# A change to a kernel

A Trainium2 kernel in raw Bass. Each change is traced through the code before it is run; then its result is given, and at the end why.

## The inputs

From the reference program:

~~~python
kernel_name = 'mk_decoder_preln_d1_seqx_r8_c8e0a4'
~~~

The reference program's inputs, by name, type and shape:

~~~text
x: float32 [32, 128, 128]
ctx_768: float32 [32, 128, 96]
L0_attn_Wh: float32 [128, 128]
L0_attn_bh: float32 [128]
L0_attn_Wq: float32 [128, 128]
L0_attn_bq: float32 [128]
L0_attn_Wk: float32 [128, 128]
L0_attn_bk: float32 [128]
L0_attn_Wv: float32 [128, 128]
L0_attn_bv: float32 [128]
L0_attn_beta: float32 [128]
L0_attn_ln_w: float32 [128]
L0_attn_ln_b: float32 [128]
L0_attn_Wo: float32 [128, 128]
L0_attn_bo: float32 [128]
L0_xattn_Wq: float32 [128, 1024]
L0_xattn_Wk: float32 [96, 1024]
L0_xattn_Wv: float32 [96, 1024]
L0_xattn_Wo: float32 [1024, 128]
L0_xattn_bo: float32 [128]
L0_ffn_gate_w: float32 [128, 8]
L0_ffn_sh_gate: float32 [128, 256]
L0_ffn_sh_up: float32 [128, 256]
L0_ffn_sh_down: float32 [256, 128]
L0_ffn_rt_gate: float32 [8, 128, 256]
L0_ffn_rt_up: float32 [8, 128, 256]
L0_ffn_rt_down: float32 [8, 256, 128]
~~~

## The kernel

This version passes the check below. Parts that the changes do not touch are left out, as marked.

~~~python
import itertools
from contextlib import ExitStack
import concourse.bass as bass
from concourse import mybir
F32 = mybir.dt.float32
F32R = mybir.dt.float32r
BF16 = mybir.dt.bfloat16
I32 = mybir.dt.int32
ALU = mybir.AluOpType
ACT = mybir.ActivationFunctionType
AX = mybir.AxisListType
P = 128
class Ring:
    def __init__(self, banks, ready, emptied):
        self.banks, self.ready, self.emptied = banks, ready, emptied
        self.order, self.engine, self.nth, self.index = [], [], [], {}
        self.claimed = 0
    def add(self, name, engine):
        self.index[name] = len(self.order)
        self.nth.append(self.engine.count(engine) + 1)
        self.order.append(name)
        self.engine.append(engine)
    def bank(self, name):
        return self.banks[self.index[name] % len(self.banks)]
    def made(self, name):
        return self.ready, self.index[name] + 1
    def freed(self, name):
        k = self.index[name]
        return self.emptied[self.engine[k]], self.nth[k]
    def tenant(self, name):
        k = self.index[name]
        assert k == self.claimed, (name, self.order[self.claimed])
        self.claimed += 1
        return self.order[k - len(self.banks)] if k >= len(self.banks) else None
# ... lines 35 to 37 left out
def decoder_layer(nc, x, ctx_in, Wh, bh, Wq, bq, Wk, bk, Wv, bv, beta, ln_w, ln_b, Wo, bo,
                  XWq, XWk, XWv, XWo, Xbo, gate_w, sh_gate, sh_up, sh_down, rt_gate, rt_up, rt_down,
                  r_scratch, routed, out):
    B, S, D = x.shape
    DE = ctx_in.shape[2]
    INNER = XWq.shape[1]
    DH = 64
    XH = INNER // DH
    AH = 16
    E, _, I = rt_gate.shape
    GB = 4
    NG = B // GB
    NC = 4
    NK = INNER // P
# ... lines 52 to 62 left out
    with ctx:
        def sb(name, shape, dt=F32):
            return ctx.enter_context(nc.sbuf_tensor(name, shape, dt))
        def sem(name):
            return ctx.enter_context(nc.semaphore(name))
# ... lines 68 to 70 left out
        wq_hi = sb("wq_hi", [P, D], F32R)
        wq_lo = sb("wq_lo", [P, D], F32R)
        wkvh_hi = sb("wkvh_hi", [P, 3 * D], F32R)
        wkvh_lo = sb("wkvh_lo", [P, 3 * D], F32R)
        wo = sb("wo", [P, D])
        bq_col = sb("bq_col", [P, 1])
# ... lines 77 to 90 left out
        ctx_nat = sb("ctx_nat", [P, GB, DE])
        ctxT_hi = sb("ctxT_hi", [DE, 2, GB * S], F32R)
        ctxT_lo = sb("ctxT_lo", [DE, 2, GB * S], F32R)
        xn2T_hi = sb("xn2T_hi", [P, 2, GB * S], F32R)
        xn2T_lo = sb("xn2T_lo", [P, 2, GB * S], F32R)
        x1b = sb("x1b", [P, 2, GB, D])
        xn = sb("xn", [P, GB, D])
        xnT_hi = sb("xnT_hi", [P, GB * S], F32R)
        xnT_lo = sb("xnT_lo", [P, GB * S], F32R)
        qsT = sb("qsT", [P, GB * S])
        kvm = sb("kvm", [P, GB, KVW])
        rden1 = sb("rden1", [P, GB, AH])
        x1 = sb("x1", [P, GB, D])
# ... lines 104 to 107 left out
        qT = sb("qT", [P, 2, NK, 2 * S])
# ... lines 109 to 113 left out
        mneg = sb("mneg", [P, 2, XH])
        den = sb("den", [P, 2, XH])
        rden = sb("rden", [P, 2, XH])
        gate = sb("gate", [P, E])
        sh_gu_hi = sb("sh_gu_hi", [P, 2 * I], F32R)
        sh_gu_lo = sb("sh_gu_lo", [P, 2 * I], F32R)
        sh_dn = sb("sh_dn", [P, I // P, D])
        before = sb("before", [P, P], BF16)
# ... lines 122 to 124 left out
        x2 = sb("x2", [P, 2, GB, D])
# ... lines 126 to 129 left out
        h3 = sb("h3", [P, GB, D])
        h3T = sb("h3T", [P, GB * S])
        h3T_hi = sb("h3T_hi", [P, GB * S], F32R)
        h3T_lo = sb("h3T_lo", [P, GB * S], F32R)
# ... lines 134 to 137 left out
        score = sb("score", [P, 2, GB])
        act3 = sb("act3", [P, I // P, GB * S])
        rank = sb("rank", [P, GB, E])
# ... lines 141 to 152 left out
        part = sb("part", [1, E, E])
        tiles_to = sb("tiles_to", [1, E])
        taken = sb("taken", [1, E + 1])
        first = sb("first", [1, E + 1])
# ... lines 157 to 165 left out
        xin, hkv, attn, hw, hb = [s1_work[:, a:b] for a, b in zip(ends, ends[1:])]
        xin = xin.rearrange("p (a b n) -> p a b n", a=2, b=GB)
        hkv, attn, hw, hb = [v.rearrange("p (b n) -> p b n", b=GB) for v in (hkv, attn, hw, hb)]
        rt_gu = s1_work[:, 0:E * 2 * I]
        x1n = xn
        gT = qsT
# ... lines 172 to 184 left out
        bank = [ctx.enter_context(nc.psum_tensor(f"bank{i}", [P, 512], F32)) for i in range(8)]
# ... lines 186 to 201 left out
        xT_hi = sem("xT_high_part")
        h3_hi = sem("ffn_input_high_part")
# ... lines 204 to 210 left out
        hi_in = [sem("ctxT_high_part"), sem("x1T_high_part")]
# ... lines 212 to 217 left out
        exp_done = sem("exp_done")
# ... lines 219 to 243 left out
        act_done = sem("activation_done")
# ... lines 245 to 262 stand in the diff
        POOL_S1 = {(0, 0): "rstd of x", (0, 1): "normalise x", (1, 1): "gate terms",
                   (1, 3): "rstd of attention", (2, 3): "rstd of x1", (3, 0): "normalise x1",
                   (3, 3): "residual"}
        PE_F = {(1, 3): "turn h", (2, 0): "logits", (2, 2): "rank", (2, 1): "gate and up 0",
                (5, 0): "gate and up 1", (5, 1): "down"}
        ACT_F = {(1, 3): "copy h^T", (2, 0): "score", (2, 1): "tanh 0", (5, 0): "tanh 1"}
        DVE_F = {(1, 1): "normalise", (1, 3): "h^T low", (2, 0): "route", (2, 2): "rows", (2, 1): "activate 0",
                 (5, 0): "activate 1", (5, 1): "shared"}
# ... lines 271 to 279 left out
        MOVED.update({
# ... lines 281 to 285 left out
                 (1, "project second pair"): (-1, 1), (1, "second pair"): (-1, 1)})
        def steps_at(table_, starts, n, b):
            return [(g, step) for g, a in enumerate(starts) for (slot, beat), step in table_.items()
# ... lines 289 to 309 stand in the diff
            early = [("k", pair, i) for pair, i in EARLY_K.get((n, b), ())]
            part = "k" if n % 2 else "q"
            pair = (n + 3) // 2 if n % 2 else (n + 2) // 2
            return early + [(part, pair, b)] * ((2 if part == "k" else 0) <= pair < B // 2)
        def v_of(n, b):
            if (n, b) == (-4, 1):
                return [(0, 0), (0, 1)]
            return [(n + 1, b // 2)] * (b % 2 and 0 < n + 1 < B)
        def qk_engine(part, pair, i):
# ... lines 319 to 325 stand in the diff
                for m, half in v_of(n, b):
# ... lines 327 to 358 stand in the diff
            def load_x(g):
# ... lines 360 to 382 left out
            sp.dma_start(gate[:], gate_w).then_inc(wm_in, 16)
            sp.dma_start(rawgu[:, 0:I], sh_gate).then_inc(wm_in, 16)
            sp.dma_start(rawgu[:, I:], sh_up).then_inc(wm_in, 16)
            sp.dma_start(sh_dn[:], sh_down.rearrange("(k p) n -> p k n", p=P)).then_inc(wm_in, 16)
# ... lines 387 to 398 stand in the diff
            sp.dma_start(gu_v[:, :, I:], rt_up.rearrange("e h i -> h e i")).then_inc(wr_in, 16)
            sp.wait_ge(s_ready, 4 * (B - 2))
# ... lines 401 to 422 left out
        def _(pool):
# ... lines 424 to 426 left out
            def normalise(dst, src, k, c, g):
                pool.wait_ge(rstd_in[k], g + 1)
                nc.gpsimd.tensor_tensor(dst, src, spread(mv[:, k, :, 0], 2, D), ALU.subtract).then_inc(centred[c], 1)
                pool.wait_ge(centred[c], g)
                nc.gpsimd.tensor_tensor(dst, dst, spread(rstd[:, k], 2, D), ALU.mult).then_inc(normed[k], 1)
            def s1(g, step):
# ... lines 433 to 444 stand in the diff
# ... lines 445 to 452 left out
            def ffn(g, step):
                if step == "rstd":
                    pool.wait_ge(x2_in, g + 1)
                    nc.gpsimd.tensor_tensor(rstd3[:], var3[:], neg_half[:], ALU.pow).then_inc(rstd3_in, 1)
                if step == "record":
                    if g >= 2:
                        pool.wait_ge(routed_in[g % 2], 16 * GB * (g // 2))
                    pool.wait_ge(score_in, g + 1)
                    nc.gpsimd.tensor_tensor(record[:, g % 2, :, 0:D], h3[:], spread(score[:, 1], 2, D), ALU.mult)\
                        .then_inc(rec_h, 1)
                    nc.gpsimd.iota(record[:, g % 2, :, 2 * D].bitcast(I32), [[S, GB]], base=GB * S * g,
                                   channel_multiplier=1).then_inc(rec_t, 1)
                if step.startswith("scatter"):
                    pool.wait_ge(rows_in, g + 1)
                    pool.wait_ge(rec_x, g + 1)
                    pool.wait_ge(rec_h, g + 1)
                    pool.wait_ge(rec_t, g + 1)
                    b = int(step[-1])
                    pool.indirect_dma_start(
                        routed, bass.IndirectOffsetOnAxis(ap=row_i[:, g % 2, b:b + 1], axis=0),
                        record[:, g % 2, b, :], None).then_inc(routed_in[g % 2], 16)
# ... lines 474 to 547 left out
        def _(dve):
# ... lines 549 to 567 left out
            def made(ring, name):
                dve.wait_ge(*ring.made(name))
                return ring.bank(name)
            def s1(g, step):
                if step == "stats of x":
                    dve.wait_ge(x_in[g % 2], 16 * (g // 2 + 1))
                    stats_of(0, xin[:, g % 2])
                    if g == 0:
# ... lines 576 to 578 left out
                        nc.vector.tensor_tensor(wkvh_lo[:], rawkvh, wkvh_hi[:].bitcast(F32), ALU.subtract)
# ... lines 580 to 606 stand in the diff
                        for j in range(2):
                            last = nc.vector.tensor_tensor(
# ... lines 609 to 616 stand in the diff
# ... lines 617 to 622 left out
                if step == "gating, second half":
                    dve.wait_ge(rstd_in[1], g + 1)
                    for b in range(GB):
                        last = nc.vector.scalar_tensor_tensor(out=attn[:, b, :], in0=attn[:, b, :],
                                                              scalar=rstd[:, 1, b:b + 1], in1=hb[:, b, :],
# ... lines 628 to 642 stand in the diff
                    stats_of(2, x1)
                    if g == 0:
# ... lines 645 to 660 stand in the diff
                        last = nc.vector.tensor_scalar(h3[:, b, :], x2[:, g % 2, b, :], mv3[:, g % 2, b, 0:1],
# ... lines 662 to 719 stand in the diff
                cols = slice(8 * j, 8 * j + 8)
                nc.vector.reciprocal(rden[:, m % 2, cols], den[:, m % 2, cols]).then_inc(rec_done, 1)
# ... lines 722 to 791 left out
            for n in range(FIRST, B):
                for b in range(NC):
                    if b == 0 and live(n):
                        reciprocal(n, 1)
                    if (n, b) == (B - 1, 0):
# ... lines 797 to 811 stand in the diff
                        dve.wait_ge(w_hi, 1)
                        nc.vector.tensor_tensor(xwk_lo[:], rawk, xwk_hi[:].bitcast(F32), ALU.subtract)\
# ... lines 814 to 827 left out
                    for g, step in steps_at(DVE_S1, S1_AT, n, b):
                        if g == 0 and step == "first pair":
                            dve.wait_ge(consts, CONSTS_BIAS)
                        if g == 0 and step == "mask":
# ... lines 832 to 843 stand in the diff
                if j >= 3:
                    dve.wait_ge(dn_ready, j - 2)
                nc.vector.scalar_tensor_tensor(out=act4[:, j % 3], in0=tanh4[:, j % 2], scalar=1.0, in1=ps[:, 0:I],
                                               op0=ALU.add, op1=ALU.mult).then_inc(act_half, 1)
# ... lines 848 to 857 left out
            for j in range(TILES + 3):
# ... lines 859 to 866 left out
                if j in TABLE_STEPS:
                    if j == TABLE_STEPS[0]:
                        dve.wait_ge(*r2.freed((NG - 1, "k")))
                    second_table(TABLE_STEPS.index(j))
        @block.scalar
        def _(act):
            def made(ring, name):
                act.wait_ge(*ring.made(name))
# ... lines 875 to 911 stand in the diff
                nc.scalar.copy(probT[:, m % 2, c * 512:(c + 1) * 512], made(r1, ("T", m, c))[:])\
                    .then_inc(r1.emptied["act"], 1)
            def empty_PV(m, j):
                nc.scalar.copy(oT[:, m % 2, j * 512:(j + 1) * 512], made(r1, ("PV", m, j))[:])\
                    .then_inc(r1.emptied["act"], 1)
# ... lines 917 to 936 left out
            nc.scalar.copy(wq_hi[:], rawq1).then_inc(w1_hi, 1)
            for n in range(FIRST, B):
                for b in range(NC):
                    if (n, b) == (-1, 2):
                        act.wait_ge(wm_in, 16 * 4)
# ... lines 942 to 947 stand in the diff
                        if m == 0:
                            empty_v(m, half)
                    for piece in qk_of(n, b):
# ... lines 951 to 957 stand in the diff
                        empty_PV(n - 1, 1)
                    for g, step in steps_at(ACT_S1, S1_AT, n, b):
# ... lines 960 to 1003 left out
        def _(pe):
            def claim(ring, name):
                tenant = ring.tenant(name)
                if tenant is not None:
                    pe.wait_ge(*ring.freed(tenant))
                return ring.bank(name)
            def product3(ps, w_hi_, w_lo_, t_hi, t_lo):
# ... lines 1011 to 1089 stand in the diff
                    for b in range(1, GB):
                        for c in range(b):
                            last = pe.matmul(ps[:, b * E:(b + 1) * E], ones16[:], onehot[:, c, :],
                                             start=False, stop=(b == GB - 1 and c == b - 1))
# ... lines 1094 to 1108 stand in the diff
                    pe.wait_ge(*r1.freed(("q", pair, 2)))
# ... lines 1110 to 1121 stand in the diff
            def turn_probs(m, c):
                ps = claim(r1, ("T", m, c))
                pe.wait_ge(norm_done, NC * m + c + 1)
# ... lines 1125 to 1139 left out
            def out_product(m):
# ... lines 1141 to 1147 left out
                last.then_inc(r1.ready, 1)
            def make_qk(part, pair, i):
                ps = claim(r1, (part, pair, i))
# ... lines 1151 to 1157 stand in the diff
                    w = slice((2 * i + c) * P, (2 * i + c + 1) * P)
# ... lines 1159 to 1165 left out
                last.then_inc(r1.ready, 1)
            def make_v(m, half):
                ps = claim(r1, ("v", m, half))
# ... lines 1169 to 1175 stand in the diff
            def stay_awake(count):
# ... lines 1177 to 1180 left out
            for n in range(FIRST, B):
                for b in range(NC):
                    if (n, b) == (-4, 2):
# ... lines 1184 to 1191 stand in the diff
                        make_qk(*piece)
# ... lines 1193 to 1198 stand in the diff
                    if b == 2 and live(n - 1):
# ... lines 1200 to 1207 left out
            def vacate(name):
                pe.wait_ge(*r1.freed(name))
# ... lines 1210 to 1217 left out
            for j in range(TILES + 3):
                if j == 1:
                    out_product(B - 1)
                if j < TILES:
# ... lines 1222 to 1224 left out
                    pe.transpose(bank[0][:, 0:P], rec[:, j % RING, 0:D], ident[:]).then_inc(ft_ready, 1)
# ... lines 1226 to 1235 stand in the diff
                        pe.wait_ge(act_done, j - 3)
# ... lines 1237 to 1243 left out
                    held[j] = expert_of(j)
# ... lines 1245 to 1250 stand in the diff
                        pe.wait_ge(y_done, j - 4)
# ... lines 1252 to 1284 left out
~~~

## The check

Each version is built for the chip and then run in the instruction-level simulator with its race detector on. The run must end, and the outputs must be finite and agree with the reference within bounds. A version can fail by a data race, a semaphore race, a deadlock, NaN or inf, wrong values, a read of memory that it has not written, or a refusal by the build. The simulator fills memory that was never written with NaN and refuses most reads of bytes that still belong to an earlier tile.

## Change 1, to the kernel above

~~~diff
--- before.py
+++ after.py
@@ -245,18 +245,18 @@
         w4_in = sem("tile_weights_copied")
         dn_ready = sem("down_ready")
         y_done = sem("y_done")
-        def score_bank(m, c):
-            return bank[(NC * m + c) % 3]
-        r1 = Ring(bank[3:6], sem("r1_made"), {"act": sem("r1_emptied_act"), "dve": sem("r1_emptied_dve")})
-        r2 = Ring(bank[6:8], sem("r2_made"), {"act": sem("r2_emptied_act"), "dve": sem("r2_emptied_dve")})
+        score_bank = bank[0:NC]
+        r1 = Ring(bank[NC:], sem("r1_made"), {"act": sem("r1_emptied_act"), "dve": sem("r1_emptied_dve"),
+                                             "s1_act": sem("s1_emptied_act"), "s1_dve": sem("s1_emptied_dve"),
+                                             "ffn": sem("ffn_emptied_dve")})
         FIRST, LAST = -7, B
         S1_AT = [FIRST] + [GB * g - 6 for g in range(1, NG)]
         F_AT = [GB * g + GB for g in range(NG - 1)]
         PE_S1 = {(0, 2): "turn x", (0, 3): "project first pair", (1, 0): "project second pair",
                  (1, 1): "project q", (1, 2): "k^T v", (1, 3): "q k^T v", (2, 2): "turn gated",
-                 (2, 0): "turn context", (2, 3): "output", (3, 2): "turn x1"}
+                 (2, 1): "turn context", (2, 3): "output", (3, 2): "turn x1"}
         ACT_S1 = {(0, 2): "copy x^T", (1, 1): "sigmoids", (2, 2): "copy gated^T",
-                  (2, 0): "context high", (3, 2): "x1^T high"}
+                  (2, 1): "context high", (3, 2): "x1^T high"}
         DVE_S1 = {(0, 0): "stats of x", (0, 2): "x^T low", (0, 3): "first pair", (1, 0): "second pair", (1, 2): "mask",
                   (1, 3): "attention", (2, 0): "gating, first half", (2, 1): "gating, second half",
                   (2, 1.5): "context low", (2, 3): "x1", (3, 2): "x1^T low"}
@@ -289,21 +289,21 @@
                     if MOVED.get((g, step), (a + slot, int(beat))) == (n, b)]
         PE_TAIL = {3: ["turn h"], 4: ["logits"], 5: ["gate and up 0"], 6: ["rank"], 7: ["gate and up 1"],
                    9: ["down"]}
-        ACT_TAIL = {3: ["copy h^T"], 4: ["score"], 5: ["tanh 0"], 7: ["tanh 1"]}
+        ACT_TAIL = {3: ["copy h^T"], 5: ["score", "tanh 0"], 7: ["tanh 1"]}
         DVE_TAIL = {2: ["normalise"], 3: ["h^T low"], 4: ["route"], 5: ["activate 0"], 6: ["rows"], 7: ["activate 1"],
                     9: ["shared"]}
         POOL_TAIL = {1: ["rstd"], 6: ["record"], 9: ["scatter 0"], 10: ["scatter 1"], 11: ["scatter 2"],
                      12: ["scatter 3"]}
         TABLE_STEPS = (7, 8, 10)
         END_STEPS = range(8, 8 + E)
-        S1_BANKS = {"turn x": [(0, "dve")], "project first pair": [(1, "dve"), (2, "dve")],
-                    "project second pair": [(3, "dve"), (4, "dve")], "project q": [(5, "act")],
-                    "k^T v": [(6, "dve"), (7, "dve")], "q k^T v": [(8, "dve"), (9, "dve")],
-                    "turn gated": [(10, "act")], "output": [(11, "dve")], "turn context": [(13, "dve")],
-                    "turn x1": [(12, "dve")]}
-        F_BANKS = {"turn h": [("h", "dve")], "logits": [("l", "dve")],
-                   "gate and up 0": [("g0", "dve"), ("u0", "dve")], "rank": [("k", "dve")],
-                   "gate and up 1": [("g1", "dve"), ("u1", "dve")], "down": [("d", "dve")]}
+        S1_BANKS = {"turn x": [(0, "s1_dve")], "project first pair": [(1, "s1_dve"), (2, "s1_dve")],
+                    "project second pair": [(3, "s1_dve"), (4, "s1_dve")], "project q": [(5, "s1_act")],
+                    "k^T v": [(6, "s1_dve"), (7, "s1_dve")], "q k^T v": [(8, "s1_dve"), (9, "s1_dve")],
+                    "turn gated": [(10, "s1_act")], "output": [(11, "s1_dve")], "turn context": [(13, "s1_dve")],
+                    "turn x1": [(12, "s1_dve")]}
+        F_BANKS = {"turn h": [("h", "ffn")], "logits": [("l", "ffn")],
+                   "gate and up 0": [("g0", "ffn"), ("u0", "ffn")], "rank": [("k", "ffn")],
+                   "gate and up 1": [("g1", "ffn"), ("u1", "ffn")], "down": [("d", "ffn")]}
         EARLY_K = {(-6, 3): ((0, 0),), (-5, 0): ((0, 1), (0, 2)), (-5, 1): ((0, 3), (1, 0), (1, 1)), (-5, 3): ((1, 2),),
                    (-4, 1): ((1, 3),)}
         def qk_of(n, b):
@@ -319,7 +319,7 @@
             return "act" if i % 2 or (part == "k" and pair < 2) else "dve"
         def live(m):
             return 0 <= m < B
-        for n in range(FIRST, LAST + 1):
+        for n in range(FIRST, LAST):
             for b in range(NC):
                 if live(n):
                     r1.add(("T", n, b), "act")
@@ -327,32 +327,38 @@
                     r1.add(("v", m, half), "dve" if m else "act")
                 for piece in qk_of(n, b):
                     r1.add(piece, qk_engine(*piece))
+                for g, step in steps_at(PE_F, F_AT, n, b):
+                    if step == "gate and up 1":
+                        for u, engine in F_BANKS[step]:
+                            r1.add((g, u), engine)
                 if b == 0 and live(n - 1):
                     r1.add(("PV", n - 1, 0), "act")
                     r1.add(("PV", n - 1, 1), "act")
                 if b == 2 and live(n - 1):
                     r1.add(("out", n - 1), "dve")
-                for g, step in steps_at(PE_F, F_AT, n, b):
-                    if step == "gate and up 1":
-                        for u, engine in F_BANKS[step]:
-                            r2.add((g, u), engine)
                 for g, step in steps_at(PE_S1, S1_AT, n, b):
                     for u, engine in S1_BANKS[step]:
-                        r2.add((g, u), engine)
+                        r1.add((g, u), engine)
                 for g, step in steps_at(PE_F, F_AT, n, b):
                     if step != "gate and up 1":
                         for u, engine in F_BANKS[step]:
-                            r2.add((g, u), engine)
+                            r1.add((g, u), engine)
+        r1.add(("PV", B - 1, 0), "act")
+        r1.add(("PV", B - 1, 1), "act")
+        r1.add(("out", B - 1), "dve")
+        r2 = Ring([r1.bank(("PV", B - 1, 0)), r1.bank(("PV", B - 1, 1))], sem("r2_made"), {"ffn": sem("r2_emptied_dve")})
         for step in itertools.chain.from_iterable(PE_TAIL.values()):
             for u, engine in F_BANKS[step]:
                 r2.add((NG - 1, u), engine)
+        def ffn_ring(g):
+            return r2 if g == NG - 1 else r1
         CONSTS_FIRST = 3
         CONSTS_BIAS = CONSTS_FIRST + 3
         CONSTS_S1 = CONSTS_BIAS + D // AH
         CONSTS = CONSTS_S1 + 14
         TABLE_1, TAILS, TABLE_2 = 15, 16, 27
-        gu_bank = [bank[2], r1.bank(("PV", B - 1, 0)), r1.bank(("PV", B - 1, 1))]
-        down_bank = [bank[1], r1.bank(("out", B - 1))]
+        gu_bank = score_bank[1:]
+        down_bank = [r1.bank(("T", B - 1, NC - 1)), r1.bank(("out", B - 1))]
         block = ctx.enter_context(nc.Block())
         @block.sync
         def _(sp):
@@ -387,12 +393,12 @@
             sp.wait_ge(consts, CONSTS)
             sp.dma_start(routed[E * REGION:E * REGION + P, :], blank[:]).then_inc(blank_in, 16)
             for g in range(1, NG):
-                sp.wait_ge(*r2.made((g - 1, 13)))
+                sp.wait_ge(*r1.made((g - 1, 13)))
                 load_ctx(g)
                 if g + 1 < NG:
                     sp.wait_ge(x1_in, g)
                     load_x(g + 1)
-            sp.wait_ge(*r2.made((NG - 1, 10)))
+            sp.wait_ge(*r1.made((NG - 1, 10)))
             sp.wait_ge(x1_in, NG)
             gu_v = rt_gu.rearrange("p (e c) -> p e c", e=E)
             sp.dma_start(gu_v[:, :, 0:I], rt_gate.rearrange("e h i -> h e i")).then_inc(wr_in, 16)
@@ -433,12 +439,12 @@
                 if step == "rstd of x":
                     rstd_of(0, g)
                 if step == "normalise x" and g > 0:
-                    pool.wait_ge(*r2.made((g - 1, 12)))
+                    pool.wait_ge(*r1.made((g - 1, 12)))
                     normalise(xn[:], xin[:, g % 2], 0, 0, g)
                 if step == "normalise x1" and g > 0:
                     normalise(x1n[:], x1[:], 2, 1, g)
                 if step == "gate terms":
-                    pool.wait_ge(*r2.freed((g, 4)))
+                    pool.wait_ge(*r1.freed((g, 4)))
                     nc.gpsimd.tensor_tensor(hw[:], hkv[:, :, 0:D], spread(lnw_bc[:], 1, GB), ALU.mult)
                     nc.gpsimd.tensor_tensor(hb[:], hkv[:, :, 0:D], spread(lnb_bc[:], 1, GB), ALU.mult)\
                         .then_inc(gate_in, 1)
@@ -580,27 +586,27 @@
                         nc.vector.tensor_tensor(wq_lo[:], rawq1, wq_hi[:].bitcast(F32), ALU.subtract)\
                             .then_inc(w1_lo, 1)
                 if step == "x^T low":
-                    ps = made(r2, (g, 0))
+                    ps = made(r1, (g, 0))
                     dve.wait_ge(xT_hi, g + 1)
                     nc.vector.tensor_tensor(xnT_lo[:], ps[:], xnT_hi[:].bitcast(F32), ALU.subtract)\
-                        .then_inc(r2.emptied["dve"], 1)
+                        .then_inc(r1.emptied["s1_dve"], 1)
                 if step in ("first pair", "second pair"):
                     for u in ((1, 2) if step == "first pair" else (3, 4)):
-                        ps = made(r2, (g, u))
+                        ps = made(r1, (g, u))
                         if u == 1 and g > 0:
                             dve.wait_ge(gate_in, g)
                         nc.vector.tensor_tensor(hkv[:, u - 1, 0:3 * D], ps[:, 0:3 * D], b_hkv[:], ALU.add)\
-                            .then_inc(r2.emptied["dve"], 1)
+                            .then_inc(r1.emptied["s1_dve"], 1)
                 if step == "mask":
                     for u in (6, 7):
-                        ps = made(r2, (g, u))
+                        ps = made(r1, (g, u))
                         for j in range(2):
                             last = nc.vector.tensor_tensor(kvm[:, 2 * (u - 6) + j, :],
                                                            ps[:, j * KVW:(j + 1) * KVW], head_mask[:], ALU.mult)
-                        last.then_inc(r2.emptied["dve"], 1)
+                        last.then_inc(r1.emptied["s1_dve"], 1)
                 if step == "attention":
                     for u in (8, 9):
-                        ps = made(r2, (g, u))
+                        ps = made(r1, (g, u))
                         v = ps[:, 0:2 * KVW].rearrange("p (b n) -> p b n", n=KVW)
                         b0 = 2 * (u - 8)
                         link(nc.vector.reciprocal(rden1[:, b0:b0 + 2, :], v[:, :, D:KVW]))
@@ -609,8 +615,8 @@
                                 attn[:, b0 + j, :].rearrange("p (m h) -> p m h", h=AH),
                                 v[:, j, 0:D].rearrange("p (m h) -> p m h", h=AH),
                                 spread(rden1[:, b0 + j, :], 1, D // AH), ALU.mult)
-                        last.then_inc(r2.emptied["dve"], 1)
-                    dve.wait_ge(*r2.freed((g, 9)))
+                        last.then_inc(r1.emptied["s1_dve"], 1)
+                    dve.wait_ge(*r1.freed((g, 9)))
                     stats_of(1, attn)
                 if step == "gating, first half":
                     dve.wait_ge(stat_in[1], g + 1)
@@ -628,15 +634,15 @@
                                                               op0=ALU.mult, op1=ALU.add)
                     last.then_inc(normed[1], 1)
                 if step == "x1":
-                    ps = made(r2, (g, 11))
+                    ps = made(r1, (g, 11))
                     if g == 0:
                         dve.wait_ge(wl_in, 16 * 4)
                     else:
                         dve.wait_ge(x1b_in, g)
                     t = ps[:].rearrange("p (b n) -> p b n", n=D)
                     nc.vector.tensor_tensor(x1[:], t, spread(bo_bc[:], 1, GB), ALU.add)\
-                        .then_inc(r2.emptied["dve"], 1)
-                    dve.wait_ge(*r2.freed((g, 11)))
+                        .then_inc(r1.emptied["s1_dve"], 1)
+                    dve.wait_ge(*r1.freed((g, 11)))
                     nc.vector.scalar_tensor_tensor(out=x1[:], in0=x1[:], scalar=0.0, in1=xin[:, g % 2],
                                                    op0=ALU.max, op1=ALU.add).then_inc(x1_in, 1)
                     dve.wait_ge(x1_in, g + 1)
@@ -645,16 +651,17 @@
                         s1(1, "stats of x")
                         normalise_first(x1n, x1, 2)
                 if step == "context low":
-                    ps = made(r2, (g, 13))
+                    ps = made(r1, (g, 13))
                     dve.wait_ge(hi_in[0], g + 1)
                     nc.vector.tensor_tensor(ctxT_lo[:, g % 2], ps[0:DE, :], ctxT_hi[:, g % 2].bitcast(F32),
-                                            ALU.subtract).then_inc(r2.emptied["dve"], 1)
+                                            ALU.subtract).then_inc(r1.emptied["s1_dve"], 1)
                 if step == "x1^T low":
-                    ps = made(r2, (g, 12))
+                    ps = made(r1, (g, 12))
                     dve.wait_ge(hi_in[1], g + 1)
                     nc.vector.tensor_tensor(xn2T_lo[:, g % 2], ps[:], xn2T_hi[:, g % 2].bitcast(F32),
-                                            ALU.subtract).then_inc(r2.emptied["dve"], 1)
+                                            ALU.subtract).then_inc(r1.emptied["s1_dve"], 1)
             def ffn(g, step):
+                ring = ffn_ring(g)
                 if step == "normalise":
                     dve.wait_ge(rstd3_in, g + 1)
                     for b in range(GB):
@@ -662,58 +669,58 @@
                                                        rstd3[:, b:b + 1], ALU.subtract, ALU.mult)
                     last.then_inc(h3_in, 1)
                 if step == "h^T low":
-                    ps = made(r2, (g, "h"))
+                    ps = made(ring, (g, "h"))
                     dve.wait_ge(h3_hi, g + 1)
                     nc.vector.tensor_tensor(h3T_lo[:], ps[:], h3T_hi[:].bitcast(F32), ALU.subtract)\
-                        .then_inc(r2.emptied["dve"], 1)
+                        .then_inc(ring.emptied["ffn"], 1)
                 if step == "route":
-                    ps = made(r2, (g, "l"))
+                    ps = made(ring, (g, "l"))
                     lg = ps[:, 0:GB * E].rearrange("p (b e) -> p b e", e=E)
                     nc.vector.tensor_reduce(top[:], lg, AX.X, ALU.max).then_inc(top_in, 1)
                     dve.wait_ge(top_in, g + 1)
                     nc.vector.tensor_tensor(found[:], lg, spread(top[:], 2, E), ALU.is_equal)\
-                        .then_inc(r2.emptied["dve"], 1)
-                    dve.wait_ge(*r2.freed((g, "l")))
+                        .then_inc(ring.emptied["ffn"], 1)
+                    dve.wait_ge(*ring.freed((g, "l")))
                     link(nc.vector.tensor_tensor(found[:], found[:], expert_m[:], ALU.mult))
                     link(nc.vector.tensor_reduce(pick[:], found[:], AX.X, ALU.min))
                     nc.vector.tensor_tensor(onehot[:], expert_m[:], spread(pick[:], 2, E), ALU.is_equal)\
                         .then_inc(oh_in, 1)
                 if step in ("activate 0", "activate 1"):
                     k = int(step[-1])
-                    gps = r2.bank((g, f"g{k}"))
+                    gps = ring.bank((g, f"g{k}"))
                     dve.wait_ge(tanh_in, 2 * g + k + 1)
                     nc.vector.scalar_tensor_tensor(out=act3[:, k, :], in0=act3[:, k, :], scalar=1.0, in1=gps[:],
-                                                   op0=ALU.add, op1=ALU.mult).then_inc(r2.emptied["dve"], 1)
-                    ups = made(r2, (g, f"u{k}"))
-                    dve.wait_ge(*r2.freed((g, f"g{k}")))
+                                                   op0=ALU.add, op1=ALU.mult).then_inc(ring.emptied["ffn"], 1)
+                    ups = made(ring, (g, f"u{k}"))
+                    dve.wait_ge(*ring.freed((g, f"g{k}")))
                     nc.vector.scalar_tensor_tensor(out=act3[:, k, :], in0=act3[:, k, :], scalar=0.5, in1=ups[:],
-                                                   op0=ALU.mult, op1=ALU.mult).then_inc(r2.emptied["dve"], 1)
+                                                   op0=ALU.mult, op1=ALU.mult).then_inc(ring.emptied["ffn"], 1)
                 if step == "rows":
                     dve.wait_ge(score_t, g + 1)
                     nc.vector.tensor_scalar(score[:, 1, :], score[:, 0, :], 0.5, 0.5, ALU.mult, ALU.add)\
                         .then_inc(score_in, 1)
-                    ps = made(r2, (g, "k"))
+                    ps = made(ring, (g, "k"))
                     link(nc.vector.tensor_tensor(rank[:], ps[:, 0:GB * E].rearrange("p (b e) -> p b e", e=E),
                                                  spread(next_row[:], 1, GB), ALU.add))
                     nc.vector.tensor_tensor(next_row[:], ps[:, GB * E:GB * E + E], next_row[:], ALU.add)\
-                        .then_inc(r2.emptied["dve"], 1)
+                        .then_inc(ring.emptied["ffn"], 1)
                     link(nc.vector.tensor_tensor(rank[:], rank[:], onehot[:], ALU.mult))
                     link(nc.vector.tensor_reduce(row_f[:], rank[:], AX.X, ALU.add))
                     if g >= 2:
                         dve.wait_ge(routed_in[g % 2], 16 * GB * (g // 2))
                     nc.vector.tensor_copy(row_i[:, g % 2, :], row_f[:]).then_inc(rows_in, 1)
                 if step == "shared":
-                    ps = made(r2, (g, "d"))
+                    ps = made(ring, (g, "d"))
                     if g >= 2:
                         dve.wait_ge(routed_in[g % 2], 16 * GB * (g // 2))
                     nc.vector.tensor_tensor(record[:, g % 2, :, D:2 * D], ps[:].rearrange("p (b n) -> p b n", n=D),
-                                            x2[:, g % 2], ALU.add).then_inc(r2.emptied["dve"], 1)
-                    dve.wait_ge(*r2.freed((g, "d")))
+                                            x2[:, g % 2], ALU.add).then_inc(ring.emptied["ffn"], 1)
+                    dve.wait_ge(*ring.freed((g, "d")))
                     dve.sem_inc(rec_x, 1)
             def row_max(m, c):
                 dve.wait_ge(s_ready, NC * m + c + 1)
                 nc.vector.tensor_reduce(mneg[:, m % 2, c * NC:(c + 1) * NC],
-                                        score_bank(m, c)[:].rearrange("p (h k) -> p h k", k=S), AX.X, ALU.max,
+                                        score_bank[c][:].rearrange("p (h k) -> p h k", k=S), AX.X, ALU.max,
                                         negate=True).then_inc(max_done, 1)
             def reciprocal(m, j):
                 dve.wait_ge(exp_done, NC * m + 2 * j + 2)
@@ -797,15 +804,21 @@
                         fill_first_table()
                     if b == 2 and live(n + 1):
                         reciprocal(n + 1, 0)
-                    if b % 2 == 0 and live(n + 1):
-                        row_max(n + 1, b)
-                        row_max(n + 1, b + 1)
+                    if b == 2 and live(n + 1):
+                        row_max(n + 1, 2)
+                        row_max(n + 1, 3)
                     for m, half in v_of(n, b):
                         if m > 0:
                             empty_v(m, half)
                     for piece in qk_of(n, b):
                         if qk_engine(*piece) == "dve":
                             empty_qk(*piece)
+                    for g, step in steps_at(DVE_F, F_AT, n, b):
+                        if step == "activate 1":
+                            ffn(g, step)
+                    if b == 0 and live(n + 1):
+                        row_max(n + 1, 0)
+                        row_max(n + 1, 1)
                     if b == 2 and live(n - 1):
                         residual(n - 1)
                     if (n, b) == (FIRST + 1, 1):
@@ -832,12 +845,13 @@
                             dve.wait_ge(consts, CONSTS_S1)
                         s1(g, step)
                     if (n, b) == (B - 2, 0):
-                        dve.wait_ge(*r2.freed((NG - 2, "k")))
+                        dve.wait_ge(*r1.freed((NG - 2, "k")))
                         first_table()
                     for g, step in steps_at(DVE_F, F_AT, n, b):
                         if g == 0 and step == "route":
                             dve.wait_ge(consts, CONSTS)
-                        ffn(g, step)
+                        if step != "activate 1":
+                            ffn(g, step)
             def activate(j):
                 dve.wait_ge(gu_tanh, j + 1)
                 ps = gu_bank[j % 3]
@@ -875,37 +889,38 @@
                 return ring.bank(name)
             def s1(g, step):
                 if step == "copy x^T":
-                    nc.scalar.copy(xnT_hi[:], made(r2, (g, 0))[:]).then_inc(xT_hi, 1)
+                    nc.scalar.copy(xnT_hi[:], made(r1, (g, 0))[:]).then_inc(xT_hi, 1)
                 if step == "sigmoids":
-                    act.wait_ge(*r2.freed((g, 4)))
+                    act.wait_ge(*r1.freed((g, 4)))
                     nc.scalar.activation(hkv[:, :, D:2 * D], hkv[:, :, D:2 * D], ACT.Sigmoid).then_inc(k_sig, 1)
-                    ps = made(r2, (g, 5))
+                    ps = made(r1, (g, 5))
                     if g == 0:
                         act.wait_ge(bq_in, 16)
-                    nc.scalar.activation(qsT[:], ps[:], ACT.Sigmoid, bias=bq_col[:]).then_inc(r2.emptied["act"], 1)
+                    nc.scalar.activation(qsT[:], ps[:], ACT.Sigmoid, bias=bq_col[:]).then_inc(r1.emptied["s1_act"], 1)
                 if step == "copy gated^T":
-                    nc.scalar.copy(gT[:], made(r2, (g, 10))[:]).then_inc(r2.emptied["act"], 1)
+                    nc.scalar.copy(gT[:], made(r1, (g, 10))[:]).then_inc(r1.emptied["s1_act"], 1)
                 if step == "context high":
-                    nc.scalar.copy(ctxT_hi[:, g % 2], made(r2, (g, 13))[0:DE, :]).then_inc(hi_in[0], 1)
+                    nc.scalar.copy(ctxT_hi[:, g % 2], made(r1, (g, 13))[0:DE, :]).then_inc(hi_in[0], 1)
                 if step == "x1^T high":
-                    nc.scalar.copy(xn2T_hi[:, g % 2], made(r2, (g, 12))[:]).then_inc(hi_in[1], 1)
+                    nc.scalar.copy(xn2T_hi[:, g % 2], made(r1, (g, 12))[:]).then_inc(hi_in[1], 1)
             def ffn(g, step):
+                ring = ffn_ring(g)
                 if step == "copy h^T":
-                    nc.scalar.copy(h3T_hi[:], made(r2, (g, "h"))[:])
-                    nc.scalar.copy(h3T[:], r2.bank((g, "h"))[:]).then_inc(h3_hi, 1)
+                    nc.scalar.copy(h3T_hi[:], made(ring, (g, "h"))[:])
+                    nc.scalar.copy(h3T[:], ring.bank((g, "h"))[:]).then_inc(h3_hi, 1)
                 if step == "score":
                     act.wait_ge(top_in, g + 1)
                     nc.scalar.activation(score[:, 0, :], top[:], ACT.Tanh, scale=0.5).then_inc(score_t, 1)
                 if step in ("tanh 0", "tanh 1"):
                     k = int(step[-1])
-                    ps = made(r2, (g, f"g{k}"))
+                    ps = made(ring, (g, f"g{k}"))
                     nc.scalar.activation(act3[:, k, :], ps[:], ACT.Tanh, scale=0.5).then_inc(tanh_in, 1)
             def exp_chunk(m, c):
                 act.wait_ge(max_done, NC * m + c + 1)
                 for i in range(NC):
                     p = c * NC + i
                     last = nc.scalar.activation(prob[:, m % 2, p * S:(p + 1) * S],
-                                                score_bank(m, c)[:, i * S:(i + 1) * S], ACT.Exp, bias=mneg[:, m % 2, p:p + 1],
+                                                score_bank[c][:, i * S:(i + 1) * S], ACT.Exp, bias=mneg[:, m % 2, p:p + 1],
                                                 accum_out=den[:, m % 2, p:p + 1])
                 last.then_inc(exp_done, 1)
             def empty_T(m, c):
@@ -942,6 +957,9 @@
                         nc.scalar.copy(sh_gu_hi[:], rawgu).then_inc(wm_hi, 1)
                     if live(n):
                         empty_T(n, b)
+                    for g, step in steps_at(ACT_F, F_AT, n, b):
+                        if step == "tanh 1" and b == 0:
+                            ffn(g, step)
                     if live(n + 1):
                         exp_chunk(n + 1, b)
                     for m, half in v_of(n, b):
@@ -951,7 +969,7 @@
                         if qk_engine(*piece) == "act":
                             empty_qk(*piece)
                     for g, step in steps_at(ACT_F, F_AT, n, b):
-                        if step == "tanh 1":
+                        if step == "tanh 1" and b > 0:
                             ffn(g, step)
                     if b == 0 and live(n - 1):
                         empty_PV(n - 1, 0)
@@ -1011,79 +1029,80 @@
                 pe.matmul(ps, w_hi_, t_hi, start=True, stop=False)
                 pe.matmul(ps, w_hi_, t_lo, start=False, stop=False)
                 return pe.matmul(ps, w_lo_, t_hi, start=False, stop=True)
-            def turned(g, u, src, wide=D):
-                ps = claim(r2, (g, u))
+            def turned(ring, g, u, src, wide=D):
+                ps = claim(ring, (g, u))
                 for b in range(GB):
                     last = pe.transpose(ps[0:wide, b * S:(b + 1) * S], src[:, b, 0:wide], ident[:])
-                last.then_inc(r2.ready, 1)
+                last.then_inc(ring.ready, 1)
             def s1(g, step):
                 if step == "turn x":
                     pe.wait_ge(normed[0], g + 1)
-                    turned(g, 0, xn)
+                    turned(r1, g, 0, xn)
                 if step in ("project first pair", "project second pair"):
-                    pe.wait_ge(*r2.freed((g, 0)))
+                    pe.wait_ge(*r1.freed((g, 0)))
                     for u in ((1, 2) if step == "project first pair" else (3, 4)):
-                        ps = claim(r2, (g, u))
+                        ps = claim(r1, (g, u))
                         product3(ps[:, 0:3 * D], xnT_hi[:, (u - 1) * S:u * S], xnT_lo[:, (u - 1) * S:u * S], wkvh_hi[:],
-                                 wkvh_lo[:]).then_inc(r2.ready, 1)
+                                 wkvh_lo[:]).then_inc(r1.ready, 1)
                 if step == "project q":
-                    product3(claim(r2, (g, 5))[:], wq_hi[:], wq_lo[:], xnT_hi[:], xnT_lo[:]).then_inc(r2.ready, 1)
+                    product3(claim(r1, (g, 5))[:], wq_hi[:], wq_lo[:], xnT_hi[:], xnT_lo[:]).then_inc(r1.ready, 1)
                 if step == "k^T v":
                     pe.wait_ge(k_sig, g + 1)
                     for u in (6, 7):
-                        ps = claim(r2, (g, u))
+                        ps = claim(r1, (g, u))
                         for j in range(2):
                             b = 2 * (u - 6) + j
                             last = pe.matmul(ps[:, j * KVW:(j + 1) * KVW], hkv[:, b, D:2 * D], hkv[:, b, 2 * D:],
                                              start=True, stop=True)
-                        last.then_inc(r2.ready, 1)
+                        last.then_inc(r1.ready, 1)
                 if step == "q k^T v":
                     for u in (8, 9):
-                        ps = claim(r2, (g, u))
-                        pe.wait_ge(*r2.freed((g, u - 2)))
+                        ps = claim(r1, (g, u))
+                        pe.wait_ge(*r1.freed((g, u - 2)))
                         for j in range(2):
                             b = 2 * (u - 8) + j
                             last = pe.matmul(ps[:, j * KVW:(j + 1) * KVW], qsT[:, b * S:(b + 1) * S], kvm[:, b, :],
                                              start=True, stop=True)
-                        last.then_inc(r2.ready, 1)
+                        last.then_inc(r1.ready, 1)
                 if step == "turn gated":
                     pe.wait_ge(normed[1], g + 1)
-                    turned(g, 10, attn)
+                    turned(r1, g, 10, attn)
                 if step == "output":
-                    ps = claim(r2, (g, 11))
-                    pe.wait_ge(*r2.freed((g, 10)))
+                    ps = claim(r1, (g, 11))
+                    pe.wait_ge(*r1.freed((g, 10)))
                     if g == 0:
                         pe.wait_ge(wo_in, 16)
                     for b in range(GB):
                         last = pe.matmul(ps[:, b * D:(b + 1) * D], gT[:, b * S:(b + 1) * S], wo[:],
                                          start=True, stop=True)
-                    last.then_inc(r2.ready, 1)
+                    last.then_inc(r1.ready, 1)
                 if step == "turn context":
                     pe.wait_ge(c_in, 16 * (g + 1))
-                    turned(g, 13, ctx_nat, DE)
+                    turned(r1, g, 13, ctx_nat, DE)
                 if step == "turn x1":
                     pe.wait_ge(normed[2], g + 1)
-                    turned(g, 12, x1n)
+                    turned(r1, g, 12, x1n)
             def ffn(g, step):
+                ring = ffn_ring(g)
                 if step == "turn h":
                     pe.wait_ge(h3_in, g + 1)
-                    turned(g, "h", h3)
+                    turned(ring, g, "h", h3)
                 if step == "logits":
-                    ps = claim(r2, (g, "l"))
-                    pe.wait_ge(*r2.freed((g, "h")))
+                    ps = claim(ring, (g, "l"))
+                    pe.wait_ge(*ring.freed((g, "h")))
                     if g == 0:
                         pe.wait_ge(wm_lo, 1)
                     for b in range(GB):
                         last = pe.matmul(ps[:, b * E:(b + 1) * E], h3T[:, b * S:(b + 1) * S], gate[:],
                                          start=True, stop=True)
-                    last.then_inc(r2.ready, 1)
+                    last.then_inc(ring.ready, 1)
                 if step in ("gate and up 0", "gate and up 1"):
                     k = int(step[-1])
                     for name, c0 in ((f"g{k}", k * P), (f"u{k}", I + k * P)):
-                        product3(claim(r2, (g, name))[:], sh_gu_hi[:, c0:c0 + P], sh_gu_lo[:, c0:c0 + P], h3T_hi[:],
-                                 h3T_lo[:]).then_inc(r2.ready, 1)
+                        product3(claim(ring, (g, name))[:], sh_gu_hi[:, c0:c0 + P], sh_gu_lo[:, c0:c0 + P], h3T_hi[:],
+                                 h3T_lo[:]).then_inc(ring.ready, 1)
                 if step == "rank":
-                    ps = claim(r2, (g, "k"))
+                    ps = claim(ring, (g, "k"))
                     pe.wait_ge(oh_in, g + 1)
                     pe.matmul(ps[:, 0:GB * E], before[:], onehot[:].rearrange("p b e -> p (b e)"),
                               start=True, stop=False)
@@ -1094,15 +1113,15 @@
                     for b in range(GB):
                         last = pe.matmul(ps[:, GB * E:GB * E + E], ones16[:], onehot[:, b, :],
                                          start=(b == 0), stop=(b == GB - 1))
-                    last.then_inc(r2.ready, 1)
+                    last.then_inc(ring.ready, 1)
                 if step == "down":
-                    ps = claim(r2, (g, "d"))
-                    pe.wait_ge(*r2.freed((g, "u1")))
+                    ps = claim(ring, (g, "d"))
+                    pe.wait_ge(*ring.freed((g, "u1")))
                     for b in range(GB):
                         for k in range(I // P):
                             last = pe.matmul(ps[:, b * D:(b + 1) * D], act3[:, k, b * S:(b + 1) * S], sh_dn[:, k, :],
                                              start=(k == 0), stop=(k == I // P - 1))
-                    last.then_inc(r2.ready, 1)
+                    last.then_inc(ring.ready, 1)
             def scores(m, j):
                 pair, cols = m // 2, slice((m % 2) * S, (m % 2) * S + S)
                 if j == 0 and m % 2 == 0:
@@ -1110,12 +1129,12 @@
                     pe.wait_ge(*r1.freed(("q", pair, 3)))
                     if m == 0:
                         pe.wait_ge(*r1.freed(("k", pair, 3)))
-                if 2 * m + j > 0:
-                    pe.wait_ge(exp_done, NC * m + 2 * j - 1)
+                if m > 0:
+                    pe.wait_ge(exp_done, NC * (m - 1) + 2 * j + 2)
                 for i in range(4):
                     for half in range(2):
                         rows = slice(DH * half, DH * half + DH)
-                        last = pe.matmul(score_bank(m, 2 * j + half)[:, i * S:(i + 1) * S], qT[rows, pair % 2, 4 * j + i, cols],
+                        last = pe.matmul(score_bank[2 * j + half][:, i * S:(i + 1) * S], qT[rows, pair % 2, 4 * j + i, cols],
                                          kT[rows, pair % 2, 4 * j + i, cols], start=True, stop=True)
                         if i == 3:
                             last.then_inc(s_ready, 1)
@@ -1151,7 +1170,7 @@
                 g = pair // 2
                 cols = slice((pair % 2) * 2 * S, (pair % 2) * 2 * S + 2 * S)
                 if i == 0:
-                    pe.wait_ge(*r2.freed((g, 12 if part == "q" else 13)))
+                    pe.wait_ge(*r1.freed((g, 12 if part == "q" else 13)))
                     if pair == 0:
                         pe.wait_ge(w_lo, 1 if part == "k" else 2)
                 for c in range(2):
@@ -1169,7 +1188,7 @@
                 g, b = m // GB, m % GB
                 keys, cols = slice(b * S, (b + 1) * S), slice(half * 512, (half + 1) * 512)
                 if m == 0:
-                    pe.wait_ge(*r2.freed((g, 13)))
+                    pe.wait_ge(*r1.freed((g, 13)))
                     pe.wait_ge(w_lo, 3)
                 product3(ps[:], ctxT_hi[:, g % 2, keys], ctxT_lo[:, g % 2, keys], xwv_hi[:, cols], xwv_lo[:, cols])\
                     .then_inc(r1.ready, 1)
@@ -1184,8 +1203,6 @@
                         stay_awake(8)
                     if live(n):
                         turn_probs(n, b)
-                    if b % 2 == 0 and live(n + 1):
-                        scores(n + 1, b // 2)
                     for m, half in v_of(n, b):
                         make_v(m, half)
                     for piece in qk_of(n, b):
@@ -1193,6 +1210,9 @@
                     for g, step in steps_at(PE_F, F_AT, n, b):
                         if step == "gate and up 1":
                             ffn(g, step)
+                    if b == 0 and live(n + 1):
+                        scores(n + 1, 0)
+                        scores(n + 1, 1)
                     if b == 0 and live(n - 1):
                         prob_v(n - 1, 0)
                         prob_v(n - 1, 1)
@@ -1226,10 +1246,6 @@
                 if 0 <= j - 1 < TILES:
                     if j == 1:
                         pe.wait_ge(exp_done, NC * B)
-                    if j == 2:
-                        vacate(("PV", B - 1, 0))
-                    if j == 3:
-                        vacate(("PV", B - 1, 1))
                     pe.wait_ge(ft_copied, j)
                     pe.wait_ge(w4_in, j)
                     if j > 3:
@@ -1245,6 +1261,8 @@
                 if 0 <= j - 3 < TILES:
                     e = held.pop(j - 3)
                     pe.wait_ge(act_done, j - 2)
+                    if j == 3:
+                        vacate(("T", B - 1, NC - 1))
                     if j == 4:
                         vacate(("out", B - 1))
                     if j > 4:
~~~

### Trace

1. Hunks in order.
   - Banks: scores get the fixed banks 0-3. `r1` takes banks 4-7, with release keys `act`, `dve`, `s1_act`, `s1_dve`, `ffn`. "turn context" and "context high" move from (2,0) to (2,1).
   - Tables: tail "score" moves from step 4 to 5, and release keys are renamed in `S1_BANKS` and `F_BANKS`.
   - Registration: S1 and FFN units join `r1`, and the loop ends at B-1. `PV`/`out` of B-1 are added by hand. `r2` is a tail ring over the two last PV banks, `gu_bank` is banks 1-3, and `down_bank` is the banks of `T(B-1,3)` and `out(B-1)`.
   - SP, Pool: `r2` waits become `r1` waits.
   - DVE: waits and releases renamed, `row_max` reads `score_bank[c]`, "activate 1" moves before `row_max` 0 and 1 at b=0.
   - ACT: renames, "tanh 1" before `exp_chunk` when b=0.
   - PE: renames, a new score wait, both `scores` calls at b=0 after "gate and up 1". The vacates of PV at j=2 and j=3 go, and one of `T(B-1,3)` is added at j=3.

2. Score banks. `scores(m, j)` writes banks 2j and 2j+1 and waits `exp_done >= NC*(m-1)+2j+2`. For m=1, j=0 that is 2: chunks 0 and 1 of m=0 are read out. For m=1, j=1 it is 4. m=0 needs no wait. For m=B-1, j=1 it is 4(B-2)+4, all of B-2. Each exp follows the DVE maximum through `max_done`, so both readers of the bank are covered.
   `s_ready` rises for half 0 then half 1 at i=3, so chunk c is signalled as 4m+c+1, which `row_max` waits for. TensorE matmuls complete in program order, per the Trainium skill's TensorE page. The two row halves (partitions 0-63 and 64-127) write different banks, as the PSUM page requires of different row tiles.

3. Can early `scores(n+1,1)` at b=0 lack q or k? For m=2p the beat is n=2p-1; q of pair p is made at n=2p-2, beats 0-3, and k one n earlier (pairs 0 and 1 by `EARLY_K`). `scores` waits the q pieces 2 and 3 at j=0, one per releasing engine (i=2 `dve`, i=3 `act`). Both calls now run after that wait. Closed.

4. Claim order against registration. Registered per beat: T, v, qk, "gate and up 1", PV, out, S1, other FFN. PE issues `turn_probs`, `make_v`, `make_qk`, "gate and up 1", `scores` (no ring), `prob_v`, then `out_product` under b=2. The S1 and remaining FFN calls at lines 1200-1207 are left out; the `claimed` assert would stop the build on a mismatch. The printed part matches.

5. Release counting: `freed` gives the nth release of one key, so each engine must release in ring order per key.
   - `act`: ACT runs `empty_T`, `empty_v` (m=0), `empty_qk`, `empty_PV`; same as registered.
   - `dve`: `empty_v`, `empty_qk`, `residual`; same.
   - `s1_dve`, for g≥1: 0, 1, 2, 3, 4, 6, 7, 8, 9, 13, 11, 12; 13 is at (2,1) and "context low" at (2,1.5), whose `int(beat)` is 1, before "x1" at (2,3).
   - `s1_act`: 5, 10.
   - `ffn`, where `MOVED` changes nothing: h, l, g0, u0, k, g1, u1, d, all on DVE at matching beats.
   Each semaphore has one incrementing engine, so no wait can be met by two sources.

6. Is group 0's context in time? `EARLY_K` at (-6,3) makes k(0,0), which waits `freed((0,13))`, while the unmoved "turn context" of group 0 would be at (-5,1). The old position (-5,0) was too late as well, so the `MOVED` entries (lines partly left out) must place group 0. For g≥1 the new beat is (4g-4,1); the first k use is n=4g-3. Closed for g≥1.

7. Deadlock over four banks, beat (n,0) with "gate and up 1". PE sequence, at the beats that still make a qk unit: T(n,0), qk(i=0), g1, u1, scores, PV0, PV1. g1 and u1 need units no later than the previous beat's. PV0 has tenant T(n,0), emptied first by ACT. PV1 has tenant qk(i=0), emptied by DVE before "activate 1". ACT then runs "tanh 1", which needs only g1, before `exp_chunk(n+1,0)`. DVE runs "activate 1", which needs "tanh 1", then `row_max`. ACT's exp needs that `row_max`, and PE's scores precede PV. Had "tanh 1" stayed behind `exp_chunk`, DVE and ACT would wait on each other; the moved line prevents it.
   Later S1 claims may need PV banks, which ACT empties after exp; everything exp needs is already issued.

8. With b>0, "tanh 1" runs after `exp_chunk(n+1,b)`. Chunk 1 needs `row_max` from DVE beat 0; chunks 2 and 3 need `row_max` at the head of DVE beat 2, ahead of "activate 1". No cycle.

9. Beat without "gate and up 1", b=2: DVE begins with `reciprocal(n+1,0)`, needing exp chunk 1 of n+1 from ACT beat 1, then maxima 2 and 3, whose scores were issued at beat 0. PE waits `norm_done` for T(n,2), which depends on `reciprocal(n,1)` at DVE beat 0, the first thing there. Closed.
   S1 plus FFN at n=4g+6, b=2 ("turn x", "rank"): PE and DVE both take S1 first. Closed by equal order.
   Group 1's "second pair" moved to (-1,1) shares the beat with "project q". PE claims 3, 4, 5; DVE empties 3 and 4; ACT's sigmoids wait `freed((1,4))`. No circle.

10. Tail ring: `r2`'s first two claims have tenant `None`, though the banks held PV(B-1,0) and PV(B-1,1), and the vacates went. Does anything order "turn h" after ACT's emptying? PE waits `h3_in` for NG first; that needs x2 of the last row, hence `residual(B-1)`, hence `out_product(B-1)`, which reads the oT that `empty_PV` writes. The wait `pe.wait_ge(h3_in, g + 1)` precedes the claim. "logits" claims next and is later on PE. Closed. `r2` has its own ready semaphore from 0, and tail order h, l, g0, u0, k, g1, u1, d matches DVE's tail.

11. Tile banks: `gu_bank` is banks 1-3; at j=1 PE waits `exp_done >= NC*B`, so all scores are read. Bank 0 takes record transposes at j=0. PE has by then waited `norm_done` for chunk 3 of B-1, which follows its exp, and ACT's earlier chunk-0 exp. `r2` and `gu_bank` do not overlap.
   `down_bank`: at j=3 `vacate(("T", B-1, NC-1))`, at j=4 `out`. The units T(B-1,3), PV0, PV1, out take four distinct banks if no unit of group NG-2 stands after the last T; v and qk give none at n=B-1. `MOVED` decides the FFN units there and is partly left out.

12. Tail "score" at step 5 still follows "route" at 4 and precedes "rows" at 6, which waits `score_t`. Step 5's "tanh 0" follows it on ACT and needs only g0. Closed.

13. Other reads of the names: the second table keeps `r2.freed((NG-1,"k"))`, a tail unit; the first uses `r1.freed((NG-2,"k"))`. SP's and Pool's `made` waits use `r1` indices. `stay_awake` writes a bank not printed.

14. Weighing: no fault stands in the printed lines. The riskiest access is the tail's unguarded claim of the two PV banks, closed by the `h3_in` wait; next is the b=0 beat across ACT and DVE, closed by "tanh 1" ahead of `exp_chunk`. Remaining doubt lies in `MOVED`, `stay_awake` and the left-out tail. Forecast: the version passes.

Verdict before the run: it passes the check (chance of passing: 80 in 100).

### Result

The version failed with a data race.

~~~text
RaceCondition: Single-core race (core 0)
READ(qsT) without proper synchronization with prior op WRITE(qsT) which is Activation instruction #38, but this READ is only synchronized with Activation instructions through #37.
Prior Instruction I-3988 : ACT Activation wait:S[r1_made]>=34 out=[dt.float32@qsT_set:[[512, 128], [1, 512]]] in=[dt.float32@bank5_set:[[512, 128], [1, 512]], dt.float32@bq_col_set:[[1, 128], [1, 1]], 1, 0] func=ActivationFunctionType.Sigmoid  update:S[s1_emptied_act]++1
Current Instruction I-6496 :  PE Matmult wait:S[s1_emptied_dve]>=18 out=[dt.float32@bank4_set:[[512, 128], [1, 144]]] in=[dt.float32@kvm_set:[[576, 128], [1, 144]], dt.float32@qsT_set:[[512, 128], [1, 128]]] start_tensor_calc=True stop_tensor_calc=True tile_size=(128, 128) tile_position=(0, 0) 
~~~

## Trying a fix

The PE matmul of "q k^T v" reads qsT, and ACT's "sigmoids" step writes it in instruction #38, which releases unit 5 through s1_emptied_act. PE is ordered only through ACT's #37, the sigmoid behind k_sig. Its own wait, s1_emptied_dve >= 18, is 12 + 6: unit 6 of group 1, which covers kvm.
In the two-bank r2, unit 7 took unit 5's bank, so claiming it waited for that sigmoid. In the four-bank r1, r1_made >= 34 puts unit 5 at index 33 (bank 5); bank 4 fits unit 8 at index 36, whose tenant at index 32 is likely unit 4. Only unit 9 inherits unit 5, too late.
The repair must wait explicitly for unit 5 before the loop. The other printed S1 and FFN consumers checked keep an explicit or transitive wait.

~~~diff
--- before.py
+++ after.py
@@ -1057,4 +1057,5 @@
                         last.then_inc(r1.ready, 1)
                 if step == "q k^T v":
+                    pe.wait_ge(*r1.freed((g, 5)))
                     for u in (8, 9):
                         ps = claim(r1, (g, u))
~~~

The added wait counts the release made by the sigmoid that writes qsT, so both matmul units follow it whatever bank they take. It needs no new release, and unit 5 was claimed earlier on PE. ACT issues that sigmoid right after the one for k_sig, on which PE already waits in "k^T v", so no new circle appears. A second lost bank dependency may remain in the left-out lines, notably around MOVED and the tail banks. Chance of passing: 81 in 100.

The patched version passed the check.

The run confirms the cure: with the added wait the check passes, though the patched version was not run on a chip. The wait names the release of the instruction that writes `qsT`, so it adds no order beyond the dependency and gives up no part of the change. Where the try says "likely unit 4", the guess is sound: in group 1 "project second pair" and "project q" share a beat. No run tested the left-out lines it doubts separately, and the printed code shows no other place to mend.

## Why change 1 failed

A bank claim orders a later SBUF read after its write only while the release that the claim waits for comes from the write or is ordered after it. Before the change the short `bank[6:8]` ring gave that order by accident. The message names the race; the rule follows from the code. The Trainium skill's architecture page says engines synchronise only through semaphores, so a chip could read stale `qsT`; whether timing would expose it is not run.

The trace in hindsight. No step followed `qsT[:, b * S:(b + 1) * S]` in "q k^T v" back to its writer. Step 5 checked that `s1_act: 5, 10` is released in order, but never asked which PE instruction waits for unit 5. Step 9 lined up units 3, 4 and 5 for group 1 only against a deadlock. Both treated the ring as bank reuse alone and missed that a claim had also carried a data dependency.

The printed code showed it: before the change "output" waits `r2.freed((g, 10))` for `gT`, while "q k^T v" has no matching wait for unit 5. `tenant` returns `self.order[k - len(self.banks)]`, so going from two banks to four changes what each claim waits for.

Step 14's "no fault stands in the printed lines" was therefore false. The circles tested in steps 7 to 9 caused no failure in the patched version.

To carry over. When a ring of PSUM banks changes length or its units are reordered, list for each SBUF operand the wait that orders its read after its write, and check whether that wait was only a bank claim on an earlier tenant. Recount the tenants for each group, since the units that stand between differ.
